# Reordering the value-projection, head-block and query-transpose work within the pipelined attention slot on the scalar and tensor queues

A Trainium2 kernel in raw Bass, reviewed for correctness before it was run.

## The reference

~~~python
import numpy as np
import jax
import jax.numpy as jnp
def _softmax(x, axis=-1):
    return jax.nn.softmax(x, axis=axis)
def _gelu(x):
    return jax.nn.gelu(x, approximate=True)
def _silu(x):
    return jax.nn.silu(x)
def _sigmoid(x):
    return jax.nn.sigmoid(x)
def _layernorm(x, axis=-1, eps=1e-05):
    m = jnp.mean(x, axis=axis, keepdims=True)
    v = jnp.var(x, axis=axis, keepdims=True)
    return (x - m) / jnp.sqrt(v + eps)
def _scatter_add(tgt, idx, src, axis=0):
    return tgt.at[idx].add(src)
def _segment_sum(src, seg, n):
    return jax.ops.segment_sum(src, seg, n)
kernel_name = 'mk_vit_tower_d1_tok_img1024_r4_c116bf'
def setup_inputs(seed: int=0):
    np.random.seed(seed)
    _w = jnp.asarray
    def _rec_inputs():
        import jax
        import jax.numpy as jnp
        _rk = jax.random.key(seed)
        x = -0.000222058 + 0.999998 * jax.random.normal(jax.random.fold_in(_rk, 1), (64, 3, 64, 64), jnp.float32)
        return x
    x = _rec_inputs()
    def _L0_tok_setup():
        import jax, jax.numpy as jnp
        import numpy as np
        IMG, PS, C, OUT = (64, 16, 3, 256)
        NP = IMG // PS
        IN_FEAT = C * PS * PS
        key = jax.random.key(seed)
        k1, k2, k3, k4 = jax.random.split(key, 4)
        x = jax.random.normal(k1, (128, C, IMG, IMG), dtype=jnp.float32)
        W = jax.random.normal(k2, (OUT, IN_FEAT), dtype=jnp.float32) / np.sqrt(IN_FEAT)
        b = jax.random.normal(k3, (OUT,), dtype=jnp.float32) * 0.01
        pos_emb = jax.random.normal(k4, (NP * NP, OUT), dtype=jnp.float32)
        return {'x': x, 'W': W, 'b': b, 'pos_emb': pos_emb}
    _L0_tok_all = _L0_tok_setup()
    _L0_tok_in = {k: v for k, v in _L0_tok_all.items() if k in ('W', 'b', 'pos_emb')}
    del _L0_tok_all
    def _L0_attn_setup():
        import jax, jax.numpy as jnp
        import numpy as np
        D_MODEL = 256
        N_HEADS = 16
        HEAD_DIM = D_MODEL // N_HEADS
        KV_LATENT = 64
        LN_EPS = 1e-05
        def apply_rope(x):
            b, h, t, d = x.shape
            half = d // 2
            pos = jnp.arange(t, dtype=x.dtype)[:, None]
            inv_freq = 1.0 / 10000.0 ** (jnp.arange(half, dtype=x.dtype) / half)
            angles = pos * inv_freq[None, :]
            sin = jnp.sin(angles)[None, None]
            cos = jnp.cos(angles)[None, None]
            x1, x2 = (x[..., :half], x[..., half:])
            return jnp.concatenate([x1 * cos - x2 * sin, x1 * sin + x2 * cos], axis=-1)
        key = jax.random.key(seed)
        ks = jax.random.split(key, 6)
        d, L = (D_MODEL, KV_LATENT)
        s = 1.0 / np.sqrt(d)
        sl = 1.0 / np.sqrt(L)
        return {'x': jax.random.normal(ks[0], (2, 512, d), dtype=jnp.float32), 'W_q': jax.random.uniform(ks[1], (d, d), jnp.float32, -s, s), 'W_dkv': jax.random.uniform(ks[2], (d, L), jnp.float32, -s, s), 'W_uk': jax.random.uniform(ks[3], (L, d), jnp.float32, -sl, sl), 'W_uv': jax.random.uniform(ks[4], (L, d), jnp.float32, -sl, sl), 'W_o': jax.random.uniform(ks[5], (d, d), jnp.float32, -s, s), 'ln_gamma': jnp.ones((L,), jnp.float32), 'ln_beta': jnp.zeros((L,), jnp.float32)}
    _L0_attn_all = _L0_attn_setup()
    _L0_attn_in = {k: v for k, v in _L0_attn_all.items() if k in ('W_q', 'W_dkv', 'W_uk', 'W_uv', 'W_o', 'ln_gamma', 'ln_beta')}
    del _L0_attn_all
    def _L0_ffn_setup():
        import jax, jax.numpy as jnp
        import numpy as np
        DIM = 256
        INTER = 256
        N_EXPERTS = 8
        TOPK = 2
        N_SHARED = 2
        key = jax.random.key(seed)
        ks = jax.random.split(key, 10)
        s = 0.02
        return {'x': jax.random.normal(ks[0], (4, 512, DIM), dtype=jnp.float32), 'gate_w': jax.random.normal(ks[1], (N_EXPERTS, DIM), dtype=jnp.float32) * s, 'gate_bias': jax.random.normal(ks[2], (N_EXPERTS,), dtype=jnp.float32) * s, 'w1': jax.random.normal(ks[3], (N_EXPERTS, INTER, DIM), dtype=jnp.float32) * s, 'w3': jax.random.normal(ks[4], (N_EXPERTS, INTER, DIM), dtype=jnp.float32) * s, 'w2': jax.random.normal(ks[5], (N_EXPERTS, DIM, INTER), dtype=jnp.float32) * s, 'sw1': jax.random.normal(ks[6], (N_SHARED * INTER, DIM), dtype=jnp.float32) * s, 'sw3': jax.random.normal(ks[7], (N_SHARED * INTER, DIM), dtype=jnp.float32) * s, 'sw2': jax.random.normal(ks[8], (DIM, N_SHARED * INTER), dtype=jnp.float32) * s}
    _L0_ffn_all = _L0_ffn_setup()
    _L0_ffn_in = {k: v for k, v in _L0_ffn_all.items() if k in ('gate_w', 'gate_bias', 'w1', 'w3', 'w2', 'sw1', 'sw3', 'sw2')}
    del _L0_ffn_all
    return {'x': x, 'L0_tok_W': _L0_tok_in['W'], 'L0_tok_b': _L0_tok_in['b'], 'L0_tok_pos_emb': _L0_tok_in['pos_emb'], 'L0_attn_W_q': _L0_attn_in['W_q'], 'L0_attn_W_dkv': _L0_attn_in['W_dkv'], 'L0_attn_W_uk': _L0_attn_in['W_uk'], 'L0_attn_W_uv': _L0_attn_in['W_uv'], 'L0_attn_W_o': _L0_attn_in['W_o'], 'L0_attn_ln_gamma': _L0_attn_in['ln_gamma'], 'L0_attn_ln_beta': _L0_attn_in['ln_beta'], 'L0_ffn_gate_w': _L0_ffn_in['gate_w'], 'L0_ffn_gate_bias': _L0_ffn_in['gate_bias'], 'L0_ffn_w1': _L0_ffn_in['w1'], 'L0_ffn_w3': _L0_ffn_in['w3'], 'L0_ffn_w2': _L0_ffn_in['w2'], 'L0_ffn_sw1': _L0_ffn_in['sw1'], 'L0_ffn_sw3': _L0_ffn_in['sw3'], 'L0_ffn_sw2': _L0_ffn_in['sw2']}
def reference(x, L0_tok_W, L0_tok_b, L0_tok_pos_emb, L0_attn_W_q, L0_attn_W_dkv, L0_attn_W_uk, L0_attn_W_uv, L0_attn_W_o, L0_attn_ln_gamma, L0_attn_ln_beta, L0_ffn_gate_w, L0_ffn_gate_bias, L0_ffn_w1, L0_ffn_w3, L0_ffn_w2, L0_ffn_sw1, L0_ffn_sw3, L0_ffn_sw2):
    import jax
    import jax.numpy as jnp
    def _L0_tok_ref(x, W, b, pos_emb):
        import jax, jax.numpy as jnp
        import numpy as np
        IMG, PS, C, OUT = (64, 16, 3, 256)
        NP = IMG // PS
        IN_FEAT = C * PS * PS
        B = x.shape[0]
        p = x.reshape(B, C, NP, PS, NP, PS).transpose(0, 1, 2, 4, 3, 5)
        p = p.transpose(0, 2, 3, 1, 4, 5)
        p = p.reshape(B, NP * NP, IN_FEAT)
        out = jnp.einsum('bnf,of->bno', p, W) + b + pos_emb
        return out
    def _L0_attn_ref(x, W_q, W_dkv, W_uk, W_uv, W_o, ln_gamma, ln_beta):
        import jax, jax.numpy as jnp
        import numpy as np
        D_MODEL = 256
        N_HEADS = 16
        HEAD_DIM = D_MODEL // N_HEADS
        KV_LATENT = 64
        LN_EPS = 1e-05
        def apply_rope(x):
            b, h, t, d = x.shape
            half = d // 2
            pos = jnp.arange(t, dtype=x.dtype)[:, None]
            inv_freq = 1.0 / 10000.0 ** (jnp.arange(half, dtype=x.dtype) / half)
            angles = pos * inv_freq[None, :]
            sin = jnp.sin(angles)[None, None]
            cos = jnp.cos(angles)[None, None]
            x1, x2 = (x[..., :half], x[..., half:])
            return jnp.concatenate([x1 * cos - x2 * sin, x1 * sin + x2 * cos], axis=-1)
        b, t, _ = x.shape
        q = (x @ W_q).reshape(b, t, N_HEADS, HEAD_DIM).transpose(0, 2, 1, 3)
        lat = x @ W_dkv
        mu = jnp.mean(lat, axis=-1, keepdims=True)
        var = jnp.mean(jnp.square(lat - mu), axis=-1, keepdims=True)
        lat = (lat - mu) * jax.lax.rsqrt(var + LN_EPS) * ln_gamma + ln_beta
        k = (lat @ W_uk).reshape(b, t, N_HEADS, HEAD_DIM).transpose(0, 2, 1, 3)
        v = (lat @ W_uv).reshape(b, t, N_HEADS, HEAD_DIM).transpose(0, 2, 1, 3)
        q = apply_rope(q)
        k = apply_rope(k)
        scores = jnp.einsum('bhqd,bhkd->bhqk', q, k) / jnp.sqrt(jnp.float32(HEAD_DIM))
        causal = jnp.tril(jnp.ones((t, t), dtype=bool))
        scores = jnp.where(causal[None, None], scores, -jnp.inf)
        attn = jax.nn.softmax(scores, axis=-1)
        out = jnp.einsum('bhqk,bhkd->bhqd', attn, v)
        out = out.transpose(0, 2, 1, 3).reshape(b, t, D_MODEL)
        return out @ W_o
    def _L0_ffn_ref(x, gate_w, gate_bias, w1, w3, w2, sw1, sw3, sw2):
        import jax, jax.numpy as jnp
        import numpy as np
        DIM = 256
        INTER = 256
        N_EXPERTS = 8
        TOPK = 2
        N_SHARED = 2
        shape = x.shape
        xt = x.reshape(-1, shape[-1])
        scores = jax.nn.softmax((xt @ gate_w.T).astype(jnp.float32), axis=-1)
        _, idx = jax.lax.top_k(scores + gate_bias, TOPK)
        weights = jnp.take_along_axis(scores, idx, axis=1).astype(x.dtype)
        y = jnp.zeros_like(xt)
        for e in range(N_EXPERTS):
            gate_e = jnp.sum(jnp.where(idx == e, weights, 0.0), axis=1)
            h = jax.nn.silu(xt @ w1[e].T) * (xt @ w3[e].T)
            y = y + gate_e[:, None] * (h @ w2[e].T)
        z = jax.nn.silu(xt @ sw1.T) * (xt @ sw3.T) @ sw2.T
        return (y + z).reshape(shape)
    h = _L0_tok_ref(x, L0_tok_W, L0_tok_b, L0_tok_pos_emb)
    h = h + _L0_attn_ref(_layernorm(h, axis=-1), L0_attn_W_q, L0_attn_W_dkv, L0_attn_W_uk, L0_attn_W_uv, L0_attn_W_o, L0_attn_ln_gamma, L0_attn_ln_beta)
    h = h + _L0_ffn_ref(_layernorm(h, axis=-1), L0_ffn_gate_w, L0_ffn_gate_bias, L0_ffn_w1, L0_ffn_w3, L0_ffn_w2, L0_ffn_sw1, L0_ffn_sw3, L0_ffn_sw2)
    return h
_drawn_inputs = setup_inputs
def setup_inputs(seed=0):
    import zlib
    import numpy as np
    out = dict(_drawn_inputs(seed))
    spreads = {'L0_attn_ln_gamma': (1.0, 0.6), 'L0_attn_ln_beta': (0.0, 0.337)}
    factors = {'L0_tok_b': 7.317,
     'L0_ffn_gate_w': 8.0,
     'L0_ffn_gate_bias': 8.0,
     'L0_ffn_w1': 8.0,
     'L0_ffn_w3': 8.0,
     'L0_ffn_w2': 8.0,
     'L0_ffn_sw1': 3.419,
     'L0_ffn_sw3': 3.392,
     'L0_ffn_sw2': 3.357}
    for name, (base, spread) in spreads.items():
        noise = np.random.default_rng([zlib.crc32(name.encode()), seed]).standard_normal(out[name].shape)
        drawn = base * np.exp(spread * noise) if base else spread * noise
        out[name] = jnp.asarray(drawn.astype(out[name].dtype))
    for name, factor in factors.items():
        out[name] = (out[name] * factor).astype(out[name].dtype)
    return out
~~~

## The kernel before

This version passed the check below.

Parts that the change does not touch are left out, as marked.

~~~python
from contextlib import ExitStack
import numpy as np
import concourse.bass as bass
from concourse import mybir
F32 = mybir.dt.float32
F32R = mybir.dt.float32r
I32 = mybir.dt.int32
ALU = mybir.AluOpType
ACT = mybir.ActivationFunctionType
AX = mybir.AxisListType
P = 128
IMAGES, CH, IMG, PS = 64, 3, 64, 16
NP = IMG // PS
T = NP * NP
D = 256
KD = D // P
FEAT = CH * PS * PS
KF = FEAT // P
HEADS, HD = 16, 16
HALF = 2
HPH = HEADS // HALF
LAT = 64
TOKENS = IMAGES * T
TILES = TOKENS // P
IPT = P // T
QG = 32
IPG = P // QG
GROUPS = IPT // IPG
E, INTER, TOPK = 8, 256, 2
KI = INTER // P
SINTER = 2 * INTER
KS = SINTER // P
SLOT_TILES = TOKENS * TOPK // P + E
EPS = 1e-5
RING = 4
BLOCKS = SLOT_TILES // RING
C_ID = 0
C_TRI = C_ID + P
C_ONE = C_TRI + P
C_CQ = C_ONE + P
C_SQ = C_CQ + HD
C_CK = C_SQ + HD
C_SK = C_CK + HD
C_CAUSAL = C_SK + HD
C_LT = C_CAUSAL + T
C_THR = C_LT + E * E
C_TILE = C_THR + E
C_MHALF = C_TILE + SLOT_TILES
C_HEAD = C_MHALF + 1
C_IOTA = C_HEAD + HPH
C_ROW = C_IOTA + P
C_PAD = C_ROW + TOPK * TILES
C_END = C_PAD + SLOT_TILES
R_POS = 0
R_B = R_POS + D
R_GAM = R_B + D
R_BET = R_GAM + LAT
R_BIAS = R_BET + LAT
R_END = R_BIAS + E
# ... lines 60 to 71 left out
def stages(i, c):
    return {name: tile(i, c + ahead) for name, ahead in (("project", 3), ("spread", 2), ("attend", 1), ("close", 0), ("gate", -1))
            if exists(tile(i, c + ahead)[0])}
def slots(engine, slot):
# ... lines 76 to 82 left out
def build(nc, xp, w_emb, w_qd, w_kv, w_o, w_gs, w_s2, w_e13, w_e2, rows, consts, out):
    ctx = ExitStack()
    with ctx:
        def sb(name, shape, dt=F32):
            return ctx.enter_context(nc.sbuf_tensor(name, shape, dt))
        def sem(name):
            return ctx.enter_context(nc.semaphore(name))
        bank = [ctx.enter_context(nc.psum_tensor(f"bank{i}", [P, 512], F32)) for i in range(8)]
        pj = [bank[0:2], bank[2:4]]
        at = [bank[4:6], bank[6:8]]
        xn_rows = nc.dram_tensor("xn_rows", (TOKENS, D), F32).ap()
        y_rows = nc.dram_tensor("y_rows", (TOKENS * TOPK + P * SLOT_TILES, D), F32).ap()
        wemb = sb("wemb", [P, KF, D])
        wqd = sb("wqd", [P, KD, D + LAT])
        wkv = sb("wkv", [LAT, 2 * D])
        wo = sb("wo", [P, KD, D])
        wgs = sb("wgs", [P, KD, E + 2 * SINTER])
# ... lines 100 to 115 left out
        latg = [sb(f"latg{u}", [P, LAT]) for u in (0, 1)]
        latT = [sb(f"latT{u}", [LAT, P]) for u in (0, 1)]
        qT = [sb(f"qT{u}", [P, HALF * P + QG - T]) for u in (0, 1)]
        pT = [sb(f"pT{u}", [P, GROUPS * HALF * P]) for u in (0, 1)]
        NB = HALF * IPT
# ... lines 121 to 130 left out
        G = TILES * E
# ... lines 132 to 144 left out
        with ExitStack() as first:
            def sb_first(name, shape):
                return first.enter_context(nc.sbuf_tensor(name, shape, F32))
# ... lines 148 to 160 left out
        NCH = TOPK * TILES
# ... lines 162 to 167 left out
        names = """ld_const ld_row ld_emb0 ld_emb1 ld_qd ld_kv ld_o ld_s ld_e x_in0 x_in1 padded posb_ok
            emb h_ok h_stat h_aggr h_var h_rstd xn_ok xnT_ps xnT_ok qlat
            qc_ok qs_ok qr_ok l_stat l_aggr l_var l_rstd l_norm l_gam lat_ok latT_ps latT_ok qT_ps qT_ok
            k_ps kc_ok ks_ok kr_ok vT_ps vT_ok kT_ps kx_ok vx_ps vx_ok
            s_ps s_mask s_max s_sub s_exp s_sum s_rec pT_ps pT_ok pv_ps on_ok oT_ps oT_ok o_ps h2_ok
            h2_stat h2_aggr h2_var h2_rstd xn2_ok xn2T_ps xn2T_ok xn2T_kept xn2_free0 xn2_free1 g_ps lg_ok
# ... lines 174 to 183 left out
        PAIRS = TILES // 2
# ... lines 185 to 188 left out
        def shared_banks(g):
            return pj[g][0:2] if g < 2 else (at[g % 2][0], at[0][1])
        def vx_bank(u, r):
            return (at[u][1], at[u][0], at[u][1], at[u][1])[r]
# ... lines 193 to 199 left out
        def _(sp):
# ... lines 201 to 203 left out
            sp.dma_start(wqd[:], w_qd).then_inc(s["ld_qd"], 16)
            sp.dma_start(wkv[:], w_kv).then_inc(s["ld_kv"], 16)
            def patches(g):
                sp.wait_ge(s["emb"], g - 1)
# ... lines 208 to 231 left out
        def _(pool):
# ... lines 233 to 241 left out
            def slot(i, c):
                now = stages(i, c)
                if "spread" in now:
                    k, uk, _ = now["spread"]
                    pool.wait_ge(s["qs_ok"], k + 1)
                    for j in (0, 1):
                        nc.gpsimd.tensor_tensor(heads(qr[uk][:])[:, :, j, :], heads(qc[uk][:])[:, :, j, :],
                                                heads(qs[uk][:])[:, :, 1 - j, :], ALU.add).then_inc(s["qr_ok"], 1)
                if "project" in now:
                    a, ua, _ = now["project"]
                    rstd(ua, a, 8, "h")
                if "close" in now:
                    o, uo, _ = now["close"]
                    rstd(uo, o, 32, "h2")
                if "project" in now:
                    rstd(ua, a, 20, "l")
            pool.wait_ge(s["ld_const"], 16)
            slots(pool, slot)
            for n, (w, high, low) in enumerate(weight_blocks()[:E]):
                pool.wait_ge(s["w_high"], n + 1)
                nc.gpsimd.tensor_tensor(low, w, high.bitcast(F32), ALU.subtract).then_inc(s["w_low"], 1)
            pool.wait_ge(s["tok_ok"], 1)
            for u in (0, 1):
                pool.wait_ge(xn2_free[u], 16 * (1 + TILES // 2))
            def gather(j):
                nc.gpsimd.indirect_dma_start(
                    out=xg[j % RING], out_offset=None, in_=xn_rows,
                    in_offset=bass.IndirectOffsetOnAxis(ap=tb[:, 1, j:j + 1], axis=0)).then_inc(gat[j % RING], 16)
            def scatter(j):
                pool.wait_ge(s["y_ok"], j + 1)
                nc.gpsimd.indirect_dma_start(
                    out=y_rows, out_offset=bass.IndirectOffsetOnAxis(ap=tb[:, 2, j:j + 1], axis=0),
                    in_=ye[j % RING], in_offset=None).then_inc(sct[j % RING], 16)
            for j in range(RING):
                gather(j)
            pool.wait_ge(s["row_ok"], 1)
            for j in range(SLOT_TILES):
                if j + RING < SLOT_TILES:
                    pool.wait_ge(s["xgT_ps"], j + 1)
                    gather(j + RING)
                if j >= RING - 1:
                    scatter(j - RING + 1)
            for j in range(SLOT_TILES - RING + 1, SLOT_TILES):
                scatter(j)
        @block.scalar
        def _(act):
            act.dma_start(wemb[:, 0:KF // 2], w_emb[:, 0:KF // 2 * D]).then_inc(s["ld_emb0"], 16)
            act.dma_start(cst[:], consts).then_inc(s["ld_const"], 16)
            act.dma_start(xt[1][:], xp[1]).then_inc(x_in[1], 16)
            def copy(dst, src, ready, at, done):
                act.wait_ge(s[ready], at)
                nc.scalar.copy(dst, src).then_inc(s[done], 1)
            def v_blocks(u, g, hds):
                if hds[0] == 0:
                    act.wait_ge(s["padded"], 4)
                    act.wait_ge(s["vT_ps"], g + 1)
                for hd in hds:
                    m = nc.scalar.activation(vxT[u][:, :, hd, :], pj[u][0][:, 0:D].rearrange("p (a k) -> p a k", k=T),
                                             ACT.Copy, scale=cst[:, C_HEAD + hd:C_HEAD + hd + 1])
                if hds[-1] == HPH - 1:
                    m.then_inc(s["vT_ok"], 1)
            def vx_round(u, g, r):
                copy(vx[u][:, 4 * r:4 * r + 4, :].rearrange("p a b -> p (a b)"), vx_bank(u, r)[:],
                     "vx_ps", 4 * g + r + 1, "vx_ok")
            def exp(u, g):
                act.wait_ge(s["s_sub"], g + 1)
                nc.scalar.activation(sc[u][:], sc[u][:], ACT.Exp).then_inc(s["s_exp"], 1)
            def pT_copy(u, g):
                copy(pT[u][:], at[u][1][:], "pT_ps", g + 1, "pT_ok")
            def oT_copy(u, g):
                copy(oT[u][:].rearrange("p (i q) -> p i q", q=T), at[u][1][:].rearrange("p (i q) -> p i q", q=QG)[:, :, 0:T],
                     "oT_ps", g + 1, "oT_ok")
            def slot(i, c):
                now = stages(i, c)
                if "attend" in now:
                    q, uq, _ = now["attend"]
                    vx_round(uq, q, 0)
                if "spread" in now:
                    k, uk, _ = now["spread"]
                    copy(latT[uk][:], pj[uk][1][0:LAT, 0:P], "latT_ps", k + 1, "latT_ok")
                if "attend" in now:
                    for r in range(1, 4):
                        vx_round(uq, q, r)
                if "close" in now:
                    o, uo, _ = now["close"]
                    oT_copy(uo, o)
                if c == TILES - 1:
                    shared_T(1)
                if "spread" in now:
                    v_blocks(uk, k, (0, 1))
                if "project" in now:
                    a, ua, _ = now["project"]
                    copy(xnT[ua][:], pj[ua][1][:, 0:D], "xnT_ps", a + 1, "xnT_ok")
                if "spread" in now:
                    v_blocks(uk, k, (2, 3))
                if c == TILES - 2:
                    shared_T(0)
                if "attend" in now:
                    exp(uq, q)
                if "spread" in now:
                    v_blocks(uk, k, (4, 5))
                if "attend" in now:
                    pT_copy(uq, q)
                if "spread" in now:
                    v_blocks(uk, k, (6, 7))
                if c in (TILES - 3, TILES - 2):
                    shared(c - (TILES - 3))
                if "spread" in now:
                    copy(qT[uk][:, 0:D], pj[uk][0][:, 0:D], "qT_ps", k + 1, "qT_ok")
                if "close" in now:
                    copy(gxT[uo][:], at[uo][1][:, 0:D], "xn2T_ps", o + 1, "xn2T_ok")
                    nc.scalar.copy(xn2T[:, o, :], at[uo][1][:, 0:D]).then_inc(s["xn2T_kept"], 1)
            def shared(g):
                act.wait_ge(s["sh_ps"], g + 1)
                nc.scalar.activation(th[g % 2][:], pj[g % 2][0][:], ACT.Tanh, scale=0.5).then_inc(s["sh_tanh"], 1)
            def shared_T(g):
                copy(hsT[g % 2][:], shared_banks(g)[0][:], "hsT_ps", g + 1, "hsT_ok")
            slots(act, slot)
            act.wait_ge(s["d_max"], 1)
            nc.scalar.activation(rt[:, 0, :], rt[:, 0, :], ACT.Exp).then_inc(s["d_exp"], 1)
            act.wait_ge(s["ld_e"], 32 * E)
            blocks = iter(weight_blocks())
            def high_part():
                w, high, _ = next(blocks)
                nc.scalar.copy(high, w).then_inc(s["w_high"], 1)
            for _ in range(4):
                high_part()
            shared(2)
            high_part()
            for g in range(3, TILES):
                shared(g)
                shared_T(g - 1)
                for _ in range(3 if g < 5 else 1 if g < 6 else 0):
                    high_part()
            shared_T(TILES - 1)
            def experts(it, first=False, last=False):
                for u in range(RING):
                    j, b = RING * it + u, u % 2
                    if first and u == 0:
                        copy(xgT[0][:, 0, :], bank[0][:, 0:D], "xgT_ps", 1, "xgT_hi")
                        copy(xgT[1][:, 0, :], bank[1][:, 0:D], "xgT_ps", 2, "xgT_hi")
                        tanh(0, 0)
                        copy(xgT[0][:, 0, :], bank[0][:, 0:D], "xgT_ps", 3, "xgT_hi")
                    if not (last and u == RING - 1):
                        tanh(j + 1, 1 - b)
                    if not (last and u >= RING - 3):
                        copy(xgT[1 - b][:, 0, :], bank[1 - b][:, 0:D], "xgT_ps", j + 4, "xgT_hi")
                    copy(ehT[b][:, 0, :], bank[4 + b][:, 0:INTER], "ehT_ps", j + 1, "ehT_hi")
                    if not (first and u == 0):
                        result(it, u - 1)
                if last:
                    result(it, RING - 1)
            def tanh(j, b):
                act.wait_ge(s["eh_ps"], j + 1)
                nc.scalar.activation(et[b], bank[2 + b][:, 0:INTER], ACT.Tanh, scale=0.5).then_inc(s["e_tanh"], 1)
            def result(it, u):
                j, b = RING * it + u, u % 2
                n = it if u >= 0 else it - 1
                if later(n):
                    act.wait_ge(sct[u % RING], 16 * n)
                copy(ye[u % RING], bank[6 + b][:, 0:D], "y_ps", j + 1, "y_ok")
            experts(0, first=True)
            experts(1)
            with act.Fori(2, BLOCKS - 1) as it:
                experts(it)
            experts(BLOCKS - 1, last=True)
            for g in range(1, TILES, 2):
                act.wait_ge(s["f_ok"], g // 2 + 1)
                act.dma_start(out[g * P:(g + 1) * P, :], acc[:, g, :]).then_inc(s["out_b"], 16)
        @block.vector
        def _(dve):
            dve.wait_ge(s["ld_const"], 16)
            dve.wait_ge(s["ld_row"], 16)
            nc.vector.tensor_tensor(posb[:], row[:, R_POS:R_POS + D], row[:, R_B:R_B + D], ALU.add).then_inc(s["posb_ok"], 1)
            def stats(u, g, src, col, ready, tag):
                dve.wait_ge(s["posb_ok"], 1)
# ... lines 418 to 429 left out
            def embedded(u, g):
                dve.wait_ge(s["emb"], g + 1)
                nc.vector.tensor_tensor(acc[:, g, :], pj[u][0][:, 0:D], posb[:], ALU.add).then_inc(s["h_ok"], 1)
                stats(u, g, acc[:, g, :], 0, "h_ok", "h")
            def latent(u, g):
                normed(u, g, lat[u][:, 0:LAT], pj[u][0][:, D:D + LAT], 12, "l", "l_norm")
                dve.wait_ge(s["l_norm"], g + 1)
                nc.vector.tensor_tensor(latg[u][:], lat[u][:, 0:LAT], row[:, R_GAM:R_GAM + LAT], ALU.mult).then_inc(s["l_gam"], 1)
# ... lines 438 to 447 left out
            def rope_q(u, g):
                turn(u, pj[u][0][:, 0:D], qc, C_CQ, "qc_ok")
                turn(u, pj[u][0][:, 0:D], qs, C_SQ, "qs_ok")
            def k_blocks(u, g, hf):
                dve.wait_ge(s["kT_ps"], g + 1)
                kT = pj[u][1][:, hf * P:(hf + 1) * P].rearrange("p (i k) -> p i k", k=T)
                of = bc(bc(cst[:, C_HEAD:C_HEAD + HPH], T, 2), IPT, 1)
                nc.vector.tensor_tensor(kx[u][:, hf * IPT:(hf + 1) * IPT], bc(kT, HPH, 2), of, ALU.mult).then_inc(s["kx_ok"], 1)
# ... lines 456 to 486 left out
            def slot(i, c):
                now = stages(i, c)
                if "close" in now:
                    o, uo, no = now["close"]
                    attended(uo, o)
                if "spread" in now:
                    k, uk, _ = now["spread"]
                    rope_q(uk, k)
                if "gate" in now:
                    p, up, _ = now["gate"]
                    logits(up, p)
                if "project" in now:
                    a, ua, _ = now["project"]
                    embedded(ua, a)
                if "attend" in now:
                    q, uq, _ = now["attend"]
                    masked(uq, q)
                if "project" in now:
                    normed(ua, a, xn[ua][:], acc[:, a, :], 0, "h", "xn_ok")
                if "attend" in now:
                    row_max(uq, q)
                if "spread" in now:
                    dve.wait_ge(s["k_ps"], k + 1)
                    turn(uk, pj[uk][1][:, 0:D], kc, C_CK, "kc_ok")
                if "attend" in now:
                    less_max(uq, q)
                if "spread" in now:
                    turn(uk, pj[uk][1][:, 0:D], ks, C_SK, "ks_ok")
                if "close" in now:
                    residual(uo, o)
                if "spread" in now:
                    turned(uk, k, kc, ks, kr, "k")
                if "close" in now:
                    stats(uo, o, acc[:, o, :], 24, "h2_ok", "h2")
                if "project" in now:
                    stats(ua, a, pj[ua][0][:, D:D + LAT], 12, "qlat", "l")
                if "attend" in now:
                    row_sum(uq, q)
                if "close" in now:
                    norm2(uo, o, no)
                if "spread" in now:
                    k_blocks(uk, k, 0)
                if "attend" in now:
                    row_factor(uq, q)
                if "project" in now:
                    latent(ua, a)
                if "spread" in now:
                    k_blocks(uk, k, 1)
                if c == TILES - 3:
                    shared(0)
# ... lines 537 to 541 left out
            def shared(g):
                u = g % 2
                dve.wait_ge(s["sh_tanh"], g + 1)
                nc.vector.scalar_tensor_tensor(hs[u][:], th[u][:], 1.0, pj[u][0][:], ALU.add, ALU.mult).then_inc(s["sh_gate"], 1)
                dve.wait_ge(s["sh_gate"], g + 1)
                nc.vector.scalar_tensor_tensor(hs[u][:], hs[u][:], 0.5, pj[u][1][:], ALU.mult, ALU.mult).then_inc(s["sh_ok"], 1)
            def shared_add(g):
                dve.wait_ge(s["z_ps"], g + 1)
# ... lines 550 to 644 left out
                dve.wait_ge(s[got], at)
                nc.vector.tensor_tensor(dst[:, 1, :], src, dst[:, 0, :].bitcast(F32), ALU.subtract).then_inc(s[done], 1)
            def hidden(j, b):
                hps = bank[2 + b]
                dve.wait_ge(s["e_tanh"], j + 1)
                nc.vector.scalar_tensor_tensor(eh[b], et[b], 1.0, hps[:, 0:INTER], ALU.add, ALU.mult).then_inc(s["e_gate"], 1)
                dve.wait_ge(s["e_gate"], j + 1)
                nc.vector.scalar_tensor_tensor(eh[b], eh[b], tg[:, 1, j:j + 1] if isinstance(j, int) else tg[:, 1, bass.ds(j, 1)],
                                               hps[:, INTER:2 * INTER], ALU.mult, ALU.mult).then_inc(s["eh_ok"], 1)
            def experts(it, first=False, last=False):
                for u in range(RING):
                    j, b = RING * it + u, u % 2
                    if first and u == 0:
                        low(xgT[0], bank[0][:, 0:D], 1, "xgT_ok", "xgT_hi")
                        low(xgT[1], bank[1][:, 0:D], 2, "xgT_ok", "xgT_hi")
                        hidden(0, 0)
                        low(xgT[0], bank[0][:, 0:D], 3, "xgT_ok", "xgT_hi")
                    if not (last and u == RING - 1):
                        hidden(j + 1, 1 - b)
                    if not (last and u >= RING - 3):
                        low(xgT[1 - b], bank[1 - b][:, 0:D], j + 4, "xgT_ok", "xgT_hi")
                    low(ehT[b], bank[4 + b][:, 0:INTER], j + 1, "ehT_ok", "ehT_hi")
            experts(0, first=True)
            with dve.Fori(1, BLOCKS - 1) as it:
                experts(it)
            experts(BLOCKS - 1, last=True)
            for r in range(TILES // 2):
                dve.wait_ge(yg_in[r], 16)
                sum2 = yg[r][:, :, 0, :]
                nc.vector.tensor_tensor(sum2, sum2, yg[r][:, :, 1, :], ALU.add).then_inc(s["f_add"], 1)
                dve.wait_ge(s["f_add"], r + 1)
                a2 = acc[:, 2 * r:2 * r + 2, :]
                nc.vector.tensor_tensor(a2, a2, sum2, ALU.add).then_inc(s["f_ok"], 1)
        @block.tensor
        def _(pe):
            def product(dst, pairs):
                for n, (a, b) in enumerate(pairs):
                    m = nc.tensor.matmul(dst, a, b, start=n == 0, stop=n == len(pairs) - 1)
                return m
            def transposed(dst, src, blocks, done):
                for b in range(blocks):
                    m = nc.tensor.transpose(dst[:, b * P:(b + 1) * P], src[:, b * P:(b + 1) * P], ident)
                m.then_inc(s[done], 1)
            def blocks_of(t, n):
                return [t[:, k * P:(k + 1) * P] for k in range(n)]
            def embed(u, g, n, first):
                pe.wait_ge(x_in[u], 16 * (n + 1))
                if later(n):
                    pe.wait_ge(s["qT_ok"], g - 1)
                for k in range(KF):
                    if first and k == KF // 2:
                        pe.wait_ge(s["ld_emb1"], 16)
                    m = nc.tensor.matmul(pj[u][0][:, 0:D], xt[u][:, k, :], wemb[:, k, :], start=k == 0, stop=k == KF - 1)
                m.then_inc(s["emb"], 1)
                if first:
                    pe.wait_ge(s["ld_const"], 16)
                    pe.wait_ge(s["ld_qd"], 16)
                    pe.wait_ge(s["ld_kv"], 16)
                    pe.wait_ge(s["padded"], 4)
            def xn_t(u, g, n):
                pe.wait_ge(s["xn_ok"], g + 1)
                if later(n):
                    pe.wait_ge(s["kx_ok"], 2 * g - 2)
                transposed(pj[u][1], xn[u], KD, "xnT_ps")
            def q_latent(u, g):
                pe.wait_ge(s["xnT_ok"], g + 1)
                product(pj[u][0][:, 0:D + LAT], list(zip(blocks_of(xnT[u], KD), [wqd[:, k, :] for k in range(KD)])))\
                    .then_inc(s["qlat"], 1)
            def latent_t(u, g):
                pe.wait_ge(s["lat_ok"], g + 1)
                nc.tensor.transpose(pj[u][1][:, 0:P], lat[u][:], ident).then_inc(s["latT_ps"], 1)
            def keys(u, g):
                pe.wait_ge(s["latT_ok"], g + 1)
                product(pj[u][1][:, 0:D], [(latT[u][:], wkv[:, 0:D])]).then_inc(s["k_ps"], 1)
            def values_t(u, g):
                pe.wait_ge(s["qs_ok"], g + 1)
                for hf in range(HALF):
                    m = product(pj[u][0][:, hf * P:(hf + 1) * P], [(wkv[:, D + hf * P:D + (hf + 1) * P], latT[u][:])])
                m.then_inc(s["vT_ps"], 1)
            def k_t(u, g):
                pe.wait_ge(s["kr_ok"], 2 * (g + 1))
                transposed(pj[u][1], kr[u], HALF, "kT_ps")
            def q_t(u, g):
                pe.wait_ge(s["qr_ok"], 2 * (g + 1))
                pe.wait_ge(s["vT_ok"], g + 1)
                transposed(pj[u][0], qr[u], HALF, "qT_ps")
            def values(u, g, n, rounds):
                for r in rounds:
                    if r == 0 and later(n):
                        pe.wait_ge(s["xn2T_kept"], g - 1)
                    elif r == 1 and later(n):
                        pe.wait_ge(s["lg_ok"], g - 1)
                    elif r == 2:
                        pe.wait_ge(s["vx_ok"], 4 * g + 1)
                    elif r == 3:
                        pe.wait_ge(s["vx_ok"], 4 * g + 3)
                    for q in range(4):
                        m = nc.tensor.transpose(vx_bank(u, r)[:, q * P:(q + 1) * P],
                                                vxT[u][:, 4 * r + q].rearrange("p h k -> p (h k)"), ident)
                    m.then_inc(s["vx_ps"], 1)
            def by_image(b, queries, blocks):
                for hf in range(HALF):
                    for gr in range(GROUPS):
                        c = (hf * GROUPS + gr) * P
                        for n in range(IPG):
                            im = gr * IPG + n
                            m = nc.tensor.matmul(b[n * QG:(n + 1) * QG, c:c + P], queries(hf, im), blocks(hf * IPT + im),
                                                 start=True, stop=True, tile_position=(0, n * QG))
                return m
            def scores(u, g):
                pe.wait_ge(s["kx_ok"], 2 * (g + 1))
                pe.wait_ge(s["qT_ok"], g + 1)
                pe.wait_ge(s["vx_ok"], 4 * g + 2)
                by_image(at[u][0], lambda hf, im: qT[u][:, hf * P + im * T:hf * P + im * T + QG],
                         lambda n: kx[u][:, n].rearrange("p h k -> p (h k)")).then_inc(s["s_ps"], 1)
            def exps_t(u, g):
                pe.wait_ge(s["s_exp"], g + 1)
                pe.wait_ge(s["vx_ok"], 4 * g + 4)
                transposed(at[u][1], sc[u], GROUPS * HALF, "pT_ps")
            def attend(u, g):
                pe.wait_ge(s["pT_ok"], g + 1)
                by_image(at[u][0], lambda hf, im: pT[u][:, hf * GROUPS * P + im * QG:hf * GROUPS * P + (im + 1) * QG],
                         lambda n: vx[u][:, n, :]).then_inc(s["pv_ps"], 1)
            def attended_t(u, g):
                pe.wait_ge(s["on_ok"], g + 1)
                transposed(at[u][1], on[u], GROUPS * HALF, "oT_ps")
            def o_proj(u, g):
                pe.wait_ge(s["oT_ok"], g + 1)
                product(at[u][0][:, 0:D], list(zip(blocks_of(oT[u], KD), [wo[:, k, :] for k in range(KD)]))).then_inc(s["o_ps"], 1)
            def xn2_t(u, g):
                pe.wait_ge(s["xn2_ok"], g + 1)
                transposed(at[u][1], xn2[u], KD, "xn2T_ps")
            def gate(u, g):
                pe.wait_ge(s["xn2T_ok"], g + 1)
                product(at[u][0][:, 0:P], list(zip(blocks_of(gxT[u], KD), [wgs[:, k, 0:P] for k in range(KD)]))).then_inc(s["g_ps"], 1)
            def slot(i, c):
                now = stages(i, c)
                if "project" in now:
                    a, ua, na = now["project"]
                    embed(ua, a, na, c == -3)
                if "gate" in now:
                    p, up, _ = now["gate"]
                    gate(up, p)
                if c == TILES:
                    shared_up(2, 1)
                if "attend" in now:
                    q, uq, nq = now["attend"]
                    values(uq, q, nq, (0, ))
                if "spread" in now:
                    k, uk, _ = now["spread"]
                    latent_t(uk, k)
                if "attend" in now:
                    values(uq, q, nq, (1, 2))
                    scores(uq, q)
                    values(uq, q, nq, (3,))
                if "spread" in now:
                    keys(uk, k)
                if "close" in now:
                    o, uo, _ = now["close"]
                    attended_t(uo, o)
                if "spread" in now:
                    values_t(uk, k)
                if "project" in now:
                    xn_t(ua, a, na)
                if c == TILES - 2:
                    shared_t(0)
                if c == TILES - 1:
                    shared_t(1)
                if "close" in now:
                    o_proj(uo, o)
                if c in (TILES - 3, TILES - 2):
                    shared_up(c - (TILES - 3), 0)
                if c == TILES - 1:
                    shared_down(1)
                    shared_up(2, 0)
                if "project" in now:
                    q_latent(ua, a)
                if "attend" in now:
                    exps_t(uq, q)
                if "spread" in now:
                    k_t(uk, k)
                if c in (TILES - 3, TILES - 2):
                    shared_up(c - (TILES - 3), 1)
                if "attend" in now:
                    attend(uq, q)
                if "spread" in now:
                    q_t(uk, k)
                if "close" in now:
                    xn2_t(uo, o)
                if c == TILES - 2:
                    shared_down(0)
                if c == -1:
                    pe.wait_ge(s["ld_o"], 16)
                    pe.wait_ge(s["ld_s"], 32)
            def shared_up(g, n):
                u = g % 2
                if n == 0:
                    pe.wait_ge(s["xn2T_kept"], g + 1)
                    if g < 2:
                        pe.wait_ge(s["qT_ok"], TILES - 1 + g)
                        pe.wait_ge(s["kx_ok"], 2 * (TILES - 1 + g))
                    elif g < 4:
                        pe.wait_ge(s["acc_ok"], g - 1)
                    else:
                        pe.wait_ge(s["sh_ok"], g - 1)
                m = product(pj[u][n][:], [(xn2T[:, g, k * P:(k + 1) * P], wgs[:, k, E + n * SINTER:E + (n + 1) * SINTER])
                                          for k in range(KD)])
                if n == 1:
                    m.then_inc(s["sh_ps"], 1)
            def shared_t(g):
                pe.wait_ge(s["sh_ok"], g + 1)
                if 2 <= g < 4:
                    pe.wait_ge(s["lg_ok"], TILES - 3 + g)
                elif g >= 4:
                    pe.wait_ge(s["hsT_ok"], g - 1)
                transposed(shared_banks(g)[0], hs[g % 2], KS, "hsT_ps")
            def shared_down(g):
                pe.wait_ge(s["hsT_ok"], g + 1)
                if g > 2:
                    pe.wait_ge(s["acc_ok"], g)
                product(shared_banks(g)[1][:, 0:D], [(hsT[g % 2][:, k * P:(k + 1) * P], ws2[:, k, :]) for k in range(KS)])\
                    .then_inc(s["z_ps"], 1)
            pe.wait_ge(s["ld_emb0"], 16)
            slots(pe, slot)
            def shared_up2(g):
                shared_up(g, 0)
                shared_up(g, 1)
            shared_up2(3)
            pe.wait_ge(s["route"], 13)
            product(bank[7][:, 0:G], [(cst[:, C_TRI:C_TRI + P], rt[:, 5, :])])
            product(bank[7][:, G:2 * G], [(cst[:, C_ONE:C_ONE + P], rt[:, 5, :])]).then_inc(s["cnt_ps"], 1)
            shared_t(2)
            shared_up2(4)
            shared_down(2)
            shared_t(3)
            shared_up2(5)
            pe.wait_ge(s["lanes"], 3)
            for ch in range(NCH):
                if ch % 4 == 0:
                    pe.wait_ge(s["lanes"], 4 + ch // 4)
                m = nc.tensor.matmul(bank[7][:, 256:256 + 4 * SLOT_TILES], lane1[ch // 4][:, ch % 4, :],
                                     what[:, ch * 2 * SLOT_TILES:(ch + 2) * 2 * SLOT_TILES], start=ch == 0, stop=ch == NCH - 1)
            m.then_inc(s["tab_ps"], 1)
            shared_down(3)
            shared_t(4)
            for g in range(6, TILES):
                shared_up2(g)
                shared_down(g - 2)
                shared_t(g - 1)
            shared_down(TILES - 2)
            shared_t(TILES - 1)
            def gathered(t, u):
                pe.wait_ge(gat[u % RING], t * (16 // RING) + 16 * (1 + u // RING))
                transposed(bank[u % 2], xg[u % RING], KD, "xgT_ps")
            expert_reg = [pe.alloc_register(f"expert{n}") for n in range(RING + 2)]
            def experts_of(t, first, last):
                lo, hi = 0 if first else -1, RING if last else RING + 1
                regs = expert_reg[0:hi - lo]
# ... lines 903 to 908 left out
            def split_product(dst, x, weights):
                return product(dst, [(x[:, part, k * P:(k + 1) * P], w) for part, k, w in weights])
            def up_weights(e):
                return of_expert(e, we13h, we13l, 2 * INTER)
# ... lines 913 to 985 left out
def kernel(x, L0_tok_W, L0_tok_b, L0_tok_pos_emb, L0_attn_W_q, L0_attn_W_dkv, L0_attn_W_uk, L0_attn_W_uv, L0_attn_W_o,
# ... lines 987 to 991 left out
    def blocks(w, k):
        w = a(w)
        return np.ascontiguousarray(w.reshape(k, P, -1).transpose(1, 0, 2).reshape(P, -1))
    def spread(v):
        return np.broadcast_to(a(v)[None, :], (P, a(v).shape[0]))
    xs = a(x).reshape(TILES, IPT, CH, NP, PS, NP, PS).transpose(0, 2, 4, 6, 1, 3, 5).reshape(TILES, KF, P, P)
    ins = {
# ... lines 999 to 1007 left out
        "rows": np.ascontiguousarray(np.concatenate(
            [np.tile(a(L0_tok_pos_emb), (IPT, 1)), spread(L0_tok_b), spread(L0_attn_ln_gamma), spread(L0_attn_ln_beta),
             spread(L0_ffn_gate_bias)], 1)),
        "consts": constants(),
    }
    nc = bacc.Bacc("TRN2", target_bir_lowering=False, num_devices=1)
    args = [nc.dram_tensor(n, v.shape, mybir.dt.from_np(v.dtype), kind="ExternalInput").ap() for n, v in ins.items()]
    args.append(nc.dram_tensor("out", (TOKENS, D), F32, kind="ExternalOutput").ap())
# ... lines 1016 to 1019 left out
~~~

## The change

The attention front end is software-pipelined: each slot projects one tile, spreads the next older one into per-head blocks, attends a third and closes a fourth. The change moves the transposed value projection ahead of the scores on the tensor queue, so the scalar engine can write half of the head-masked value blocks while the scores, the last value transposes and the keys run. The other blocks then finish before the exponential, so `exp` and `pT_copy` run back to back. The query transposes move ahead of `attend`, so the tensor queue need not hold them until the probabilities have been copied.

~~~diff
--- before.py
+++ after.py
@@ -319,32 +319,32 @@
                 if "spread" in now:
                     k, uk, _ = now["spread"]
                     copy(latT[uk][:], pj[uk][1][0:LAT, 0:P], "latT_ps", k + 1, "latT_ok")
                 if "attend" in now:
-                    for r in range(1, 4):
-                        vx_round(uq, q, r)
+                    vx_round(uq, q, 1)
+                    vx_round(uq, q, 2)
+                if "spread" in now:
+                    v_blocks(uk, k, (0, 1, 2, 3))
+                if "attend" in now:
+                    vx_round(uq, q, 3)
                 if "close" in now:
                     o, uo, _ = now["close"]
                     oT_copy(uo, o)
                 if c == TILES - 1:
                     shared_T(1)
                 if "spread" in now:
-                    v_blocks(uk, k, (0, 1))
+                    v_blocks(uk, k, (4, 5))
                 if "project" in now:
                     a, ua, _ = now["project"]
                     copy(xnT[ua][:], pj[ua][1][:, 0:D], "xnT_ps", a + 1, "xnT_ok")
                 if "spread" in now:
-                    v_blocks(uk, k, (2, 3))
+                    v_blocks(uk, k, (6, 7))
                 if c == TILES - 2:
                     shared_T(0)
                 if "attend" in now:
                     exp(uq, q)
-                if "spread" in now:
-                    v_blocks(uk, k, (4, 5))
                 if "attend" in now:
                     pT_copy(uq, q)
-                if "spread" in now:
-                    v_blocks(uk, k, (6, 7))
                 if c in (TILES - 3, TILES - 2):
                     shared(c - (TILES - 3))
                 if "spread" in now:
                     copy(qT[uk][:, 0:D], pj[uk][0][:, 0:D], "qT_ps", k + 1, "qT_ok")
@@ -712,16 +712,16 @@
                     .then_inc(s["qlat"], 1)
             def latent_t(u, g):
                 pe.wait_ge(s["lat_ok"], g + 1)
                 nc.tensor.transpose(pj[u][1][:, 0:P], lat[u][:], ident).then_inc(s["latT_ps"], 1)
-            def keys(u, g):
+            def values_t(u, g):
                 pe.wait_ge(s["latT_ok"], g + 1)
-                product(pj[u][1][:, 0:D], [(latT[u][:], wkv[:, 0:D])]).then_inc(s["k_ps"], 1)
-            def values_t(u, g):
                 pe.wait_ge(s["qs_ok"], g + 1)
                 for hf in range(HALF):
                     m = product(pj[u][0][:, hf * P:(hf + 1) * P], [(wkv[:, D + hf * P:D + (hf + 1) * P], latT[u][:])])
                 m.then_inc(s["vT_ps"], 1)
+            def keys(u, g):
+                product(pj[u][1][:, 0:D], [(latT[u][:], wkv[:, 0:D])]).then_inc(s["k_ps"], 1)
             def k_t(u, g):
                 pe.wait_ge(s["kr_ok"], 2 * (g + 1))
                 transposed(pj[u][1], kr[u], HALF, "kT_ps")
             def q_t(u, g):
@@ -794,17 +794,18 @@
                     k, uk, _ = now["spread"]
                     latent_t(uk, k)
                 if "attend" in now:
                     values(uq, q, nq, (1, 2))
+                if "spread" in now:
+                    values_t(uk, k)
+                if "attend" in now:
                     scores(uq, q)
                     values(uq, q, nq, (3,))
                 if "spread" in now:
                     keys(uk, k)
                 if "close" in now:
                     o, uo, _ = now["close"]
                     attended_t(uo, o)
-                if "spread" in now:
-                    values_t(uk, k)
                 if "project" in now:
                     xn_t(ua, a, na)
                 if c == TILES - 2:
                     shared_t(0)
@@ -824,12 +825,12 @@
                 if "spread" in now:
                     k_t(uk, k)
                 if c in (TILES - 3, TILES - 2):
                     shared_up(c - (TILES - 3), 1)
+                if "spread" in now:
+                    q_t(uk, k)
                 if "attend" in now:
                     attend(uq, q)
-                if "spread" in now:
-                    q_t(uk, k)
                 if "close" in now:
                     xn2_t(uo, o)
                 if c == TILES - 2:
                     shared_down(0)
~~~

## The check

The check is the build for the chip, then a run in the instruction-level simulator with its race detector on. The run must end, and the outputs must be finite and agree with the reference within bounds. The ways it can end:

A. it passes
B. a data race: two accesses to the same memory (SBUF, PSUM or DRAM) that nothing orders, a PSUM bank conflict among them
C. a semaphore race: a wait that different increments can meet, or an increment or clear that is not ordered with a wait and can change what the wait sees
D. deadlock or hang: instructions wait on each other for ever, whether the build finds the cycle, the simulator stops, or the run times out
E. NaN or inf turns up in an output or on the way
F. wrong values: finite, but they differ from the reference by more than the check allows
G. a read of memory that was never written or still holds another tile's data, or an access out of bounds
H. the build refuses the kernel: no space, an operand or instruction that the hardware rules do not allow, or a check of the builder such as low-precision accumulation
I. the chip stops the program with an error

## The review, before the run

In slot c the tiles are project a=c+3, spread k=c+2, attend q=c+1, close o=c. Spread and close share one parity, project and attend the other. `pj` serves project and spread; `at` serves attend, close and gate.

**Deadlock, tensor against scalar.**
- The new tensor order is `values(0)`, `latent_t`, `values(1,2)`, `values_t`, `scores`, `values(3)`, `keys`, `attended_t`. The scalar order is round 0, `latT`, rounds 1 and 2, blocks 0–3, round 3, `oT_copy`.
- `values_t` needs `latT_ok` k+1, which the scalar queue gives before its new block. It also needs `qs_ok` k+1 from `rope_q`, second on the vector queue after `attended(o)`, whose matmuls ran in the previous slot.
- Blocks 0–3 wait on `vT_ps` k+1, now issued before `scores`.
- `scores` needs `vx_ok` 4q+2 and `values(3)` needs 4q+3. Both come from rounds 1 and 2, ahead of the moved blocks. Only `exps_t` needs 4q+4.
- `less_max` follows the wait on `k_ps`. `keys` needs nothing after round 2, so `s_sub` and `exp` are reachable.

**`q_t` before `attend`.** It waits on `qr_ok` 2(k+1), from the first work in the pool slot, and `vT_ok` k+1, from blocks 6–7, which precede `exp`. Neither needs `attend`. At c=5 the scalar queue runs `pT_copy`, `shared(0)`, then the `qT` copy. The tensor queue runs `exps_t`, `k_t`, `shared_up(0,1)`, `q_t`, `attend`. No cycle.

**Bank `pj[uk][0]`.** The vector engine reads it in both turns before `qs_ok`, then `values_t` writes, the scalar engine reads after `vT_ps`, and `q_t` overwrites after `vT_ok`. Columns D:D+LAT of tile k were consumed before `lat_ok`, which `latent_t` has already waited on. `embedded` and the latent statistics use the other parity, so no collision appears. Shared work at c=5 uses `pj[0]` while spread tile 7 uses `pj[1]`.

**Bank `pj[uk][1]`.** `keys` lost its own `latT_ok` wait. `values_t` makes that wait earlier on the same queue in the same slot, under the same `"spread" in now` condition. The scalar read of the transposed latent therefore still ends before `keys` writes.

**Banks `at[uq]`.** Round 3 is copied later, but `exps_t` still waits on `vx_ok` 4q+4 before overwriting `at[u][1]`.

**Ordering lost by moving signals.**
- `vT_ps` no longer follows `attended_t`, but `oT_copy` waits on `oT_ps`.
- `qT_ps` no longer implies that `attend(q)` finished. The scalar queue's next writes wait on `xn2T_ps`, `vx_ps` or `latT_ps`, each issued after `attend`. The Trainium skill's PSUM page says matmuls complete in program order, so these chains hold.

**`vxT`, the least trusted place.** Blocks 0–3 of tile k are now written while `values(3)` of tile k-1 may still read its own `vxT`. With two buffers this is safe: the last reader of `vxT[uk]` is tile k-2, whose 4(k-2)+4 was awaited by round 3 in the previous slot. With one aliased buffer it would be a race. The allocation is not shown, but both sides index `vxT[u]`, like the visible `qT` and `pT` pairs. At 8 KiB each, two buffers of `kx`, `vx` and `vxT` total 48 KiB, the size of one full copy of the expert weights, so later reuse would make room for pairs.

**Write to read of `vxT`.** `values(k)` in the next slot has no `vT_ok` wait of its own. `q_t(k)` has made that wait earlier in the tensor order, still true after the move.

**Counts.** Per tile there are one `vT_ps`, one `vT_ok` (blocks 6–7), one `k_ps`, one `qT_ps` and four `vx_ok`, unchanged. Heads 0–7 are each written once; `hds[0] == 0` still triggers the wait once.

**Edges.** For c ≥ 6 there is no spread, so the streams there are the old ones. At c=-2 there is spread without attend, and the order holds. `k`, `uk`, `q` and `uq` are bound before their new uses.

**Numerics.** Operands, dtypes and accumulation groups are identical; the moved products each start and stop on their own.

Chances: A 91, B 4, C 1, D 2, E 0.3, F 0.7, G 0.5, H 0.3, I 0.2.

Forecast: A.

## The result

The version passed the check.

## An earlier try

An earlier version of this change failed with a data race:

~~~text
RaceCondition: Single-core race (core 0)
WRITE(latT0) without proper synchronization with prior op READ(latT0) which is PE instruction #19, but this WRITE is only synchronized with PE instructions through #17.
Prior Instruction I-1699 :  PE Matmult out=[dt.float32@bank0_set+128:[[512, 128], [1, 128]]] in=[dt.float32@latT0_set:[[128, 64], [1, 128]], dt.float32@wkv_set+384:[[512, 64], [1, 128]]] start_tensor_calc=True stop_tensor_calc=True tile_size=(64, 128) tile_position=(0, 0)  update:S[vT_ps]++1
Current Instruction I-420 : ACT TensorCopy wait:S[latT_ps]>=1 out=[dt.float32@latT0_set:[[128, 64], [1, 128]]] in=[dt.float32@bank1_set:[[512, 64], [1, 128]]]  update:S[latT_ok]++1
~~~

From that version to this one:

~~~diff
--- before.py
+++ after.py
@@ -707,26 +707,26 @@
                     pe.wait_ge(s["kx_ok"], 2 * g - 2)
                 transposed(pj[u][1], xn[u], KD, "xnT_ps")
             def q_latent(u, g):
                 pe.wait_ge(s["xnT_ok"], g + 1)
                 product(pj[u][0][:, 0:D + LAT], list(zip(blocks_of(xnT[u], KD), [wqd[:, k, :] for k in range(KD)])))\
                     .then_inc(s["qlat"], 1)
             def latent_t(u, g):
                 pe.wait_ge(s["lat_ok"], g + 1)
                 nc.tensor.transpose(pj[u][1][:, 0:P], lat[u][:], ident).then_inc(s["latT_ps"], 1)
-            def keys(u, g):
+            def values_t(u, g):
                 pe.wait_ge(s["latT_ok"], g + 1)
-                product(pj[u][1][:, 0:D], [(latT[u][:], wkv[:, 0:D])]).then_inc(s["k_ps"], 1)
-            def values_t(u, g):
                 pe.wait_ge(s["qs_ok"], g + 1)
                 for hf in range(HALF):
                     m = product(pj[u][0][:, hf * P:(hf + 1) * P], [(wkv[:, D + hf * P:D + (hf + 1) * P], latT[u][:])])
                 m.then_inc(s["vT_ps"], 1)
+            def keys(u, g):
+                product(pj[u][1][:, 0:D], [(latT[u][:], wkv[:, 0:D])]).then_inc(s["k_ps"], 1)
             def k_t(u, g):
                 pe.wait_ge(s["kr_ok"], 2 * (g + 1))
                 transposed(pj[u][1], kr[u], HALF, "kT_ps")
             def q_t(u, g):
                 pe.wait_ge(s["qr_ok"], 2 * (g + 1))
                 pe.wait_ge(s["vT_ok"], g + 1)
                 transposed(pj[u][0], qr[u], HALF, "qT_ps")
             def values(u, g, n, rounds):
                 for r in rounds:
~~~

## Which parts matter

Each of these was run through the same check:

- the change without its part at lines 323 to 324 (from `for r in range(1, 4):`) of the kernel before: failed with a data race ("PsumBankConflict: PSUM bank conflict (core 0): Activation READ(bank0) and the earlier DVE READ(bank0) both use PSUM bank 0, partitions 0-31, and nothing orders them: the earlier instruction is DVE instruction #14 and engine Activation is only synchronized with DVE instructions through #12. Two engines may not access one 2048-byte PSUM bank within the same 32-partition quadrant at the same time, reads included and whether or not their bytes overlap (here partitions 0-127 on DVE and 0-127 on Activation): the bank is one single-ported RAM per partition and ")
- the change without its part at lines 331 to 336 (from `v_blocks(uk, k, (0, 1))`) of the kernel before: failed with a data race ("RaceCondition: Single-core race (core 0) / WRITE(blk) without proper synchronization with prior op WRITE(blk) which is Activation instruction #6, but this WRITE is only synchronized with Activation instructions through #5. / Prior Instruction I-423 : ACT Activation wait:S[vT_ps]>=1 out=[dt.float32@blk_set+4096:[[12288, 128], [128, 16], [1, 16]]] in=[dt.float32@bank0_set:[[512, 128], [1, 256]], 0, dt.float32@cst_set+561:[[737, 128], [1, 1]], 0] func=ActivationFunctionType.Copy ")
- the change without its part at lines 716 to 724 (from `def keys(u, g):`) of the kernel before: failed with a data race ("RaceCondition: Single-core race (core 0) / WRITE(latT0) without proper synchronization with prior op READ(latT0) which is PE instruction #19, but this WRITE is only synchronized with PE instructions through #17. / Prior Instruction I-1699 :  PE Matmult out=[dt.float32@bank0_set+128:[[512, 128], [1, 128]]] in=[dt.float32@latT0_set:[[128, 64], [1, 128]], dt.float32@wkv_set+384:[[512, 64], [1, 128]]] start_tensor_calc=True stop_tensor_calc=True tile_size=(64, 128) tile_position=(0, 0)  update:S[vT_ps]++1")

## Why

The riskiest spot is the latent buffer `latT`, and the earlier try decides it. The slot now calls `values_t(uk, k)` before `keys(uk, k)`, so `values_t` is the first tensor work to read `latT[uk]`. In the earlier try the wait `pe.wait_ge(s["latT_ok"], g + 1)` was still in `keys`, and `values_t` waited only for `qs_ok`. That orders it after the vector engine's rotation of q and says nothing about the scalar copy that fills `latT`.

The tool's numbers fit this exactly.
- Slot -3 issues six embedding matmuls, two transposes and two matmuls, which makes ten tensor instructions.
- Slot -2 issues six more, so `latent_t` of tile 0 is #17 and the two products of `values_t` are #18 and #19.
- The report names a read by #19 with `wkv_set+384`, which is D + P, the second half.
- The write waits for `S[latT_ps]>=1`, so it is tile 0's own copy, ordered only through #17.

The read therefore ran with nothing to hold it behind the write it needed. The run without the part at lines 716 to 724 shows the same report.

In the passing version `values_t` holds the wait. `keys` has none, but it comes later on the same in-order queue, in the same slot and under the same `"spread" in now` condition. That also keeps `keys` from overwriting `pj[u][1]` before the scalar engine has read the transposed latent there.

The second spot is bank `pj[uk][0]`. The vector engine reads it in `rope_q`, `values_t` writes it, and the scalar engine reads it in `v_blocks`. The scalar side is ordered by one conditional: `if hds[0] == 0:` followed by `act.wait_ge(s["vT_ps"], g + 1)`. Since `values_t` waited for `qs_ok`, `vT_ps` also carries the order after the vector reads.

The run without the part at lines 323 to 324 drops the group (0, 1, 2, 3), so the first call has `hds[0]` equal to 4 and no wait is made. The result is a bank 0 conflict between a scalar read and a vector read. Which vector instruction is #14 cannot be counted from the printed lines; `rope_q` fits.

The third is the partition of the heads. Every head must be written once, with head 0 first and head 7 last. Without the part at lines 331 to 336, heads 0 to 3 are written twice and heads 4 to 7 never. The detector stops on the write-after-write: the earlier write has `cst_set+561`, which is `C_HEAD`, so head 0, and waits for `S[vT_ps]>=1`, so tile 0. Further on, `vT_ok` would never have risen and `q_t` would have waited for ever; that was not run.

The fourth is `vxT`, now filled while `values(3)` of the previous tile may still be reading. That report puts head 0 of tile 0 at offset 4096 of `blk`, whose rows hold 12288 elements. One block buffer is 16 × 8 × 16 = 2048 elements, so six fit, room for two each of three kinds. The pass agrees with separate buffers. The offset of the second is not printed.

`q_t` before `attend` makes no cycle. It needs `qr_ok` from the pool and `vT_ok` from head 7, which the scalar queue issues before `exp`. No run isolates this move or the move of the `values_t` call in the slot, and nothing shown measures whether the order is faster.

## On a chip

A pass with the race detector on leaves open the real timing of the queues, and no chip run is shown. The Trainium skill's PSUM page says that overlapping accesses of two engines to one bank and quadrant end with an error status and mostly wrong data, so on a chip `pj[uk][0]` rests on the `qs_ok`, `vT_ps`, `vT_ok`, `qT_ps` and `qT_ok` chain in the code.

## The review in hindsight

The forecast was right. A step that it turned on was "`keys` lost its own `latT_ok` wait. `values_t` makes that wait earlier on the same queue in the same slot, under the same `"spread" in now` condition." The earlier try, which left the wait in `keys`, failed on exactly this point.

The ranking was less good. The review treated the moved wait as a matter of bank `pj[uk][1]` and, under deadlock, as a signal that arrives in time. It never stated the hazard that bit: the new first reader of `latT[uk]` in SBUF had to take the wait with it. It gave least trust to `vxT` instead, because the allocation was not printed.

The size in its argument there was right: the tool text shows `blk` rows of 12288 float32 elements, which is 48 KiB, the figure the review reached. Its remarks that `hds[0] == 0` still triggers the wait once and that each head is written once named the two other properties whose loss failed in the runs with a part left out.

## What to carry to other kernels

When two consumers of one buffer swap places in a queue, the wait on the producer must come before whichever now comes first; if the later one is left to rely on queue order, check that the wait is made, for the same count, whenever the later one runs. When a wait or an increment hangs on the first or last index of a group, check after regrouping that the indices still form one exact partition, with the first index leading and the last one ending. In PSUM, order two readers on different engines as well as a reader and a writer, since read against read in one bank and quadrant counts as a conflict.
